# A change to a kernel

A Trainium2 kernel in raw Bass. Each change is traced through the code before it is run; then its result is given, and at the end why.

## The inputs

The reference program's inputs, by name, type and shape:

~~~text
x: float32 [8, 256, 128]
ctx_768: float32 [8, 256, 96]
L0_xattn_W_Q: float32 [128, 128]
L0_xattn_W_K: float32 [96, 128]
L0_xattn_W_V: float32 [96, 128]
L0_xattn_W_O: float32 [128, 128]
L0_xattn_ln_lat_g: float32 [128]
L0_xattn_ln_lat_b: float32 [128]
L0_xattn_ln_in_g: float32 [96]
L0_xattn_ln_in_b: float32 [96]
L0_ffn_W_r: float32 [128, 128]
L0_ffn_W_k: float32 [128, 128]
L0_ffn_W_v: float32 [128, 128]
L0_ffn_mu_r: float32 [128]
L0_ffn_mu_k: float32 [128]
L1_xattn_Wq: float32 [128, 128]
L1_xattn_bq: float32 [128]
L1_xattn_Wk: float32 [96, 128]
L1_xattn_bk: float32 [128]
L1_xattn_Wv: float32 [96, 128]
L1_xattn_bv: float32 [128]
L1_xattn_W1: float32 [128, 256]
L1_xattn_b1: float32 [256]
L1_xattn_W2: float32 [256, 128]
L1_xattn_b2: float32 [128]
L1_ffn_router_w: float32 [8, 128]
L1_ffn_w_gate: float32 [8, 256, 128]
L1_ffn_w_up: float32 [8, 256, 128]
L1_ffn_w_down: float32 [8, 128, 256]
L2_xattn_Wq: float32 [128, 128]
L2_xattn_bq: float32 [128]
L2_xattn_Wk: float32 [96, 128]
L2_xattn_bk: float32 [128]
L2_xattn_Wv: float32 [96, 128]
L2_xattn_bv: float32 [128]
L2_xattn_Wo: float32 [128, 128]
L2_xattn_bo: float32 [128]
L2_ffn_ln_g: float32 [128]
L2_ffn_ln_b: float32 [128]
L2_ffn_rW: float32 [128, 8]
L2_ffn_rb: float32 [8]
L2_ffn_W1: float32 [8, 128, 256]
L2_ffn_b1: float32 [8, 256]
L2_ffn_W2: float32 [8, 256, 128]
L2_ffn_b2: float32 [8, 128]
L3_xattn_ln1_g: float32 [128]
L3_xattn_ln1_b: float32 [128]
L3_xattn_ln2_g: float32 [96]
L3_xattn_ln2_b: float32 [96]
L3_xattn_Wq: float32 [128, 128]
L3_xattn_bq: float32 [128]
L3_xattn_Wk: float32 [96, 128]
L3_xattn_bk: float32 [128]
L3_xattn_Wv: float32 [96, 128]
L3_xattn_bv: float32 [128]
L3_xattn_Wo: float32 [128, 128]
L3_xattn_bo: float32 [128]
L3_ffn_gate_w: float32 [8, 128]
L3_ffn_w1: float32 [8, 128, 128]
L3_ffn_w2: float32 [8, 128, 128]
L3_ffn_w3: float32 [8, 128, 128]
L3_ffn_w1s: float32 [1, 128, 128]
L3_ffn_w2s: float32 [1, 128, 128]
L3_ffn_w3s: float32 [1, 128, 128]
~~~

## The kernel

This version passes the check below. Parts that the changes do not touch are left out, as marked.

~~~python
from contextlib import ExitStack
import concourse.bass as bass
from concourse import mybir
import numpy as np
F32 = mybir.dt.float32
BF16 = mybir.dt.bfloat16
ALU = mybir.AluOpType
ACT = mybir.ActivationFunctionType
AX = mybir.AxisListType.X
P = 128
B = 8
T = 256
D = 128
C = 96
NT = B * T // P
EPS = 1e-5
NBLK = 4
BLK = B * T // NBLK
BT = BLK // P
E = 8
HEADS = {"att0": 8, "att1": 16, "att2": 8}
SLOTS = {
    "att0": [(0, 0), (0, 1), (1, 0), (1, 1), (0, 2), (2, 0)],
    "att1": [(0, 0), (0, 1), (1, 0), (1, 1), (0, 2), (2, 0), (1, 2), (2, 1), (2, 2)],
    "att2": [(0, 0), (0, 1), (1, 0), (1, 1), (0, 2), (2, 0)],
}
TWO_ONES = float(np.array([0x3F803F80], np.uint32).view(np.float32)[0])
MAXROW = 96
PACKS = {
    "consts": [("ident", 128), ("index", 8)],
    "att0": [("wq", 128), ("wk", 128), ("wv", 128), ("xg", 1), ("xb", 1), ("cg", 1), ("cb", 1), ("wo", 128)],
    "ffn0": [("wr", 128), ("wk", 128), ("wv", 128), ("mur", 1), ("muk", 1)],
    "att1": [("wq", 128), ("wk", 128), ("wv", 128), ("bq", 1), ("bk", 1), ("bv", 256),
             ("w1", 256), ("b1", 2), ("w2", 256), ("bo", 128)],
    "moe1": [("router", 8), ("wg", 2048), ("wu", 2048), ("wd", 2048)],
# ... lines 36 to 40 left out
}
STAGES = [s for s in PACKS if s != "consts"]
ATT = ("att0", "att1", "att2")
FLOWS = {"att0": ("att0", "att1"), "att2": ("att2",)}
EARLY = ("att2", 0)
EARLY_BEATS = [(), (), (), (0, 1), (2, 3), (4, 5), (6,), (7,)]
MOE = ("moe1", "moe2", "moe3")
ROW_BEATS = {8: [1, 2, 3, 4, 4, 5, 5, 6], 16: [1 + u for u in range(16)]}
MAX_CHAIN = {8: (0, 2, 2), 16: (0, 3, 3)}
RING = 8
GROUP = 4
STRIP = P // GROUP
REGIONS = 2
COL_BEAT = {8: 3, 16: 6}
GROUP_LAG = 5
VALUE_BEAT = 4
NORM_BEAT = {8: 4, 16: 7}
PLACE_BEAT = {8: 5, 16: 7}
MIX_BEATS = {"stats": (5, 5), "rstd": (6, 6), "norm": (7, 10), "turn": (3, 5), "turned": (4, 6), "rk": (6, 10), "gate": (7, 11),
             "gated": (5, 6), "mixed": (6, 7)}
CHAIN = ("turn", "finish", "turn_o", "ot", "proj", "hid", "proj2", "residual")
CHAIN_BEATS = {8: (1, 2, 4, 5, 6, None, None, 7), 16: (1, 2, 4, 5, 6, 7, 9, 10)}
H = HEADS
PER_BATCH = {s: (1, 8) for s in ATT}
PER_MIX = {"ffn0": (1, 8)}
ALL_ATT = {s: (1, 8) for s in (*ATT, "att3")}
AT_ONCE = ("moe1", "moe2", "att3", "moe3")
GROUPS = (range(0, NT - BT), range(NT - BT, NT))
ROUTE_STEPS = {"moe1": 20, "moe2": 21, "moe3": 17}
NORM_GROUPS = {s: (2, 1) for s in AT_ONCE}
EVENTS = {
    "stats_taken": {**PER_BATCH, **NORM_GROUPS},
    "moments_ready": {**PER_BATCH, **NORM_GROUPS},
    "var_ready": {**PER_BATCH, **NORM_GROUPS},
    "rstd_ready": {**PER_BATCH, **NORM_GROUPS},
    "z_ready": {**PER_BATCH, **{s: (4, 1) for s in AT_ONCE}},
    "zt_psum": {**PER_BATCH, **{s: (4, 1) for s in AT_ONCE}, "att3": (8, 1)},
# ... lines 78 to 87 left out
    "proj_psum": ALL_ATT,
    "xb_ready": {s: (1, 8) for s in ("att1", "att2", "att3")},
    "qk0_ready": PER_BATCH, "qkrest_ready": PER_BATCH, "qk1_ready": PER_BATCH, "qk2_ready": PER_BATCH,
    "rows_psum": {s: (H[s], 8) for s in ATT},
    "max_done": {s: (H[s], 8) for s in ATT},
# ... lines 93 to 95 left out
    "maxt_ready": PER_BATCH,
    "cols_psum": {s: (H[s], 8) for s in ATT},
    "exp_ready": {s: (H[s], 8) for s in ATT},
    "av_done": {s: (H[s] // GROUP, 8) for s in ATT},
    "nd_ready": {s: (REGIONS, 8) for s in ATT},
    "nd_psum": PER_BATCH,
    "den_read": PER_BATCH,
    "hid_psum": {"att1": (1, 8)},
    "hid_ready": {"att1": (1, 8)},
    "mix_stats_taken": PER_MIX,
    "mix_moments_ready": PER_MIX,
# ... lines 107 to 142 left out
class Counts:
    def __init__(self):
        self.base = {}
        for name, stages in EVENTS.items():
            total = 0
            for s in STAGES:
                self.base[name, s] = total
                per, steps = stages.get(s, (0, 0))
                total += per * steps
    def done(self, name, stage, b, k=None):
        if stage == "att1" and isinstance(b, int) and b < 0:
            stage, b = "att0", b + B
        per, steps = EVENTS[name][stage]
        base = self.base[name, stage]
        k = per - 1 if k is None else k
        if isinstance(b, int):
            if b < 0 or (b == 0 and k < 0 and stage != "att1"):
                return base
            if b >= steps:
                return base + per * steps
        return b * per + (base + k + 1)
def build(nc, args, out):
    counts = Counts()
    done = counts.done
    with ExitStack() as ctx:
        def sb(name, shape, dt=F32):
            return ctx.enter_context(nc.sbuf_tensor(name, shape, dt))
        sem = {name: ctx.enter_context(nc.semaphore(name)) for name in EVENTS}
        loaded = {name: ctx.enter_context(nc.semaphore(f"loaded_{name}"))
                  for name in (*PACKS, "x0", "ctx0", "x", "ctx", "ctxt")}
        stack_in = [ctx.enter_context(nc.semaphore(f"stack_in{i}")) for i in range(3)]
        maxrow_in = [ctx.enter_context(nc.semaphore(f"maxrow_in{i}")) for i in range(3)]
        const_ready = ctx.enter_context(nc.semaphore("const_ready"))
        maxrow_ones = ctx.enter_context(nc.semaphore("maxrow_ones"))
        rows_padded = ctx.enter_context(nc.semaphore("rows_padded"))
        values_padded = ctx.enter_context(nc.semaphore("values_padded"))
        wt_out = ctx.enter_context(nc.semaphore("wt_out"))
        scale_in = [ctx.enter_context(nc.semaphore(f"scale_in{i}")) for i in range(2)]
        stored = ctx.enter_context(nc.semaphore("stored"))
        x_sb = sb("x_sb", [P, NT, D])
        ctx_sb = sb("ctx_sb", [P, NT, C])
        ctxt_sb = sb("ctxt_sb", [C, B * T])
        cols = {s: sum(n for _, n in PACKS[s]) for s in PACKS}
        pack = {s: sb(f"pack_{s}", [P, cols[s]]) for s in PACKS if s not in MOE}
        moe_pack = sb("pack_moe", [P, max(cols[s] for s in MOE)])
        for s in MOE:
            pack[s] = moe_pack
        def par(stage, name, rows=P):
            at = 0
            for n, w in PACKS[stage]:
                if n == name:
                    return pack[stage][0:rows, at:at + w]
                at += w
            raise KeyError(name)
# ... lines 197 to 208 left out
        qk_rest = sb("qk_rest", [P, 2, T])
        qk_parts = sb("qk_parts", [P, 6, T], BF16)
        values = {n: sb(f"values{n}", [P, 3, 2, n, STRIP]) for n in (8, 16)}
        stack = [sb(f"stack{i}", [P, 16, 2, T], BF16) for i in range(3)]
        negmax_of = [sb(f"negmax{i}", [P, 2, 16]) for i in range(2)]
        negmax = negmax_of[0]
# ... lines 215 to 230 left out
        ht = sb("ht", [P, 2, 2, BLK])
        late = stack[0][:, :, :, :].rearrange("p h a t -> p (h a t)").bitcast(F32).rearrange("p (n t) -> p n t", t=BLK)
        scale_sb, zs = late[:, 0:2, :], late[:, 2:4, :]
        mix_w = {n: sb(f"mix_w{n}", [P, 2, P]) for n in ("wk", "wr")}
# ... lines 235 to 246 left out
        scratch = nc.dram_tensor("weights_t", (E, B * T), F32, kind="Internal").ap()
        ps = ctx.enter_context(nc.psum_tensor("ps", [P, 8, 512], F32))
        TURN, SIDE = 4, 7
        AV, ND = 5, 6
        def sub_heads(s):
            return H[s] // (GROUP * REGIONS)
        def turned_view(s):
            return ps[:, ND, :].rearrange("p (t h w) -> p t h w", t=2, w=STRIP // sub_heads(s))
        def row_beats(s):
            return ROW_BEATS[H[s]]
        def max_chain(link):
            return lambda s: [row_beats(s)[-1] + MAX_CHAIN[H[s]]["split turn copy".split().index(link)]]
        def head_number(s, a, u):
            return B * sum(H[t] for t in ATT[:ATT.index(s)]) + a * H[s] + u
        def slot(s, a, u):
            return head_number(s, a, u) % RING
        def wait_ring(eng, s, a, u):
            g = head_number(s, a, u) - RING
            if g >= 0:
                eng.wait_ge(sem["av_done"], g // GROUP + 1)
        def buf(s, b):
            return (B * ATT.index(s) + b) % 3
        def batch_at(flow, g):
            stages = FLOWS[flow]
            last = B * len(stages)
            if g < 0:
                return stages[0], g
            return (stages[g // B], g % B) if g < last else (stages[-1], B + g - last)
        def steps_of(flow):
            last = B * len(FLOWS[flow])
            at = lambda g: batch_at(flow, g)
            for g in range(last + 4):
                p, m, a, d, n = (at(g - lag) for lag in (0, 1, 2, 3, -1))
                heads = max([H[s] for s, b in (m, a, d) if valid(b)], default=8)
                yield g - last, heads, p, m, a, d, n
        def heads_at(flow, tail):
            return next((step[1] for step in steps_of(flow) if step[0] == tail), 0)
        def due(flow, step, u, role, beats):
            tail, total = step[0], B * len(FLOWS[flow])
            lag, at = "pmad".index(role), 0
            for back in range(3):
                if back:
                    at += heads_at(flow, tail - back)
                s, b = batch_at(flow, tail + total - lag - back)
                if not valid(b):
                    continue
                for i, k in enumerate(beats(s)):
                    if k == at + u and (back == 0 and k < step[1] or back and at <= k):
                        yield s, b, i
        def group_beats(s):
            return [GROUP * j + COL_BEAT[H[s]] + GROUP_LAG for j in range(H[s] // GROUP)]
        def column_beats(s):
            return [COL_BEAT[H[s]] + u for u in range(H[s])]
        def chain(link):
            def beats(s):
                k = CHAIN_BEATS[H[s]][CHAIN.index(link)]
                return [] if k is None or (s != "att1" and link in ("hid", "proj2")) else [region_beats(s)[-1] + k - H[s]]
            return beats
        def region_beats(s):
            per = H[s] // GROUP // REGIONS
            return [k + 1 for k in group_beats(s)[per - 1::per]]
        def mix_step(flow, g):
            return [b if flow == "att0" and valid(b) else None for b in (g - 4, g - 5, g - 6)]
        def logits_at(s, tiles):
            bank = SIDE if tiles[0] in GROUPS[1] else 1 if s == "moe3" else 5
            return ps[:, bank, tiles[0] * E:(tiles[-1] + 1) * E]
        def turn_bank(s, i):
            return (0, 1, 0, 6)[i] if s in MOE else (6, SIDE, 6, 6)[i]
        def qk_bank(s, p):
            return 6 if s == EARLY[0] and p <= 1 else TURN
        def turn_event(s, i):
            return 4 if s == "att3" and i == 3 else i
        def context_event(i):
            return 4 + i if i else 3
        def wt_bank(s, i):
            return (2, 3, SIDE, SIDE)[i] if s == "moe3" else SIDE
        def mix_at(what, heads):
            return MIX_BEATS[what][heads == 16]
        def batch_before(s, b, back):
            n = B * ATT.index(s) + b - back
            return (ATT[n // B], n % B) if n >= 0 else None
        def valid(b):
            return 0 <= b < B
        def wait(eng, name, stage, b, k=None):
            value = done(name, stage, b, k)
            if isinstance(value, int) and value <= 0:
                return
            eng.wait_ge(sem[name], value)
        def before(stage):
            names = [s for s in STAGES if s != "ffn0"]
            return names[names.index(stage) - 1] if names.index(stage) else None
        def after(stage):
            return STAGES[STAGES.index(stage) + 1]
        def wait_x(eng, stage):
            prev = before(stage)
            if prev:
                eng.wait_ge(sem["x_updated"], done("x_updated", prev, 99))
        def uses(s, b):
            return [st for st in ATT for i in range(B)
                    if buf(st, i) == buf(s, b) and (ATT.index(st), i) <= (ATT.index(s), b)]
        def stack_total(s, b):
            return sum(16 * len(SLOTS[st]) for st in uses(s, b))
        def maxrow_total(s, b):
            return 16 * len(uses(s, b))
        block = ctx.enter_context(nc.Block())
        @block.sync
        def _(sp):
            xin = args["x"].rearrange("(n p) d -> p n d", p=P)
            cin = args["ctx"].rearrange("(n p) d -> p n d", p=P)
            sp.dma_start(x_sb[:, 0:2, :], xin[:, 0:2, :]).then_inc(loaded["x0"], 16)
            sp.dma_start(ctx_sb[:, 0:2, :], cin[:, 0:2, :]).then_inc(loaded["ctx0"], 16)
            for s in ("consts", "att0"):
                sp.dma_start(pack[s][:, :], args[s]).then_inc(loaded[s], 16)
            sp.dma_start(x_sb[:, 2:, :], xin[:, 2:, :]).then_inc(loaded["x"], 16)
            sp.dma_start(ctx_sb[:, 2:, :], cin[:, 2:, :]).then_inc(loaded["ctx"], 16)
            for s in ("ffn0", "att1"):
                sp.dma_start(pack[s][:, :], args[s]).then_inc(loaded[s], 16)
            sp.dma_start(ctxt_sb[:, :], args["ctxt"]).then_inc(loaded["ctxt"], 16)
            for s in ("moe1", "att2", "att3"):
                sp.dma_start(pack[s][:, 0:cols[s]], args[s]).then_inc(loaded[s], 16)
            for flow in FLOWS:
                for g, heads, (s, p), (sm, m), (sa, a), (sd, d), (sn, n) in steps_of(flow):
                    if valid(p):
                        nh, dh, i = H[s], D // H[s], buf(s, p)
                        if s == "att1" and p < 3:
                            sp.wait_ge(rows_padded, p + 1)
                        wait(sp, "cols_psum", s, p - 3)
                        for j, (qa, kc) in enumerate(SLOTS[s]):
                            if j == 0:
                                wait(sp, "qk0_ready", s, p)
                            if j == 1:
                                wait(sp, "qk1_ready", s, p)
                            if j == 4:
                                wait(sp, "qk2_ready", s, p)
                            sp.dma_start(stack[i][j * dh:(j + 1) * dh, 0:nh, :, :],
                                         qk_parts[:, qa:3 + kc + 1:3 + kc - qa, :]).then_inc(stack_in[i], 16)
                    if (s, p) == EARLY:
                        sp.wait_ge(sem["x_updated"], done("x_updated", "moe1", 99))
                        sp.dma_start(pack["moe2"][:, 0:cols["moe2"]], args["moe2"]).then_inc(loaded["moe2"], 16)
                    if valid(m):
                        wait(sp, "maxt_ready", sm, m)
                        wait(sp, "cols_psum", sm, m - 3)
                        i = buf(sm, m)
                        sp.dma_start(stack[i][MAXROW:MAXROW + 3, 0:H[sm], 0, :], maxt[0:3 * H[sm], :])\
                            .then_inc(maxrow_in[i], 16)
            sp.wait_ge(sem["x_updated"], done("x_updated", "moe2", 99))
            sp.dma_start(pack["moe3"][:, 0:cols["moe3"]], args["moe3"]).then_inc(loaded["moe3"], 16)
            def spread(first, last):
                at = slice(first * BLK, (last + 1) * BLK)
                wait(sp, "wt_ready", "moe3", 0, last)
                sp.dma_start(scratch[:, at], wt[:, at]).then_inc(wt_out, 16)
            spread(0, NBLK - 2)
            sp.wait_ge(wt_out, 16)
            def store(blk):
                wait(sp, "x_updated", "moe3", blk)
                sp.dma_start(out.rearrange("(n p) d -> p n d", p=P)[:, blk * BT:(blk + 1) * BT, :],
                             x_sb[:, blk * BT:(blk + 1) * BT, :]).then_inc(stored, 16)
# ... lines 404 to 419 left out
        def _(dve):
# ... lines 421 to 425 left out
            def take_stats(s, n, context):
                if n < 2 and s == "att0":
                    dve.wait_ge(loaded["x" if n else "x0"], 16)
                    dve.wait_ge(loaded["ctx" if n else "ctx0"], 16)
                if n == 0 and s == "att2":
                    wait(dve, "x_updated", before(s), NBLK - 2, E - 1)
                if s == "att1":
                    wait(dve, "mixed", "ffn0", n)
                wait(dve, "rstd_ready", s, n - 1)
# ... lines 435 to 457 left out
            def stats_all(s, g, tiles):
                if tiles[-1] == NT - 1:
                    wait_x(dve, s)
                elif before(s) in MOE:
                    wait(dve, "x_updated", before(s), tiles[-1] // BT, E - 1)
                else:
                    wait(dve, "x_updated", before(s), tiles[-1] // 2)
                wait(dve, "rstd_ready", before(s), 99)
                for t in tiles:
                    last = dve.bn_stats(stats[:, t, :], x_sb[:, t, :])
                last.then_inc(sem["stats_taken"], 1)
                moments_all(s, g, tiles)
            def moments_all(s, g, tiles):
                wait(dve, "stats_taken", s, 0, g)
                for t in tiles:
                    last = dve.bn_aggr(moments[:, t, :], stats[:, t, :])
                last.then_inc(sem["moments_ready"], 1)
            def apply_all(s, g, tiles):
                wait(dve, "moments_ready", s, 0, g)
                wait(dve, "rstd_ready", s, 0, g)
                wait(dve, "zt_psum", before(s), 99)
                for t in tiles:
                    last = dve.tensor_scalar(z[:, t, :], x_sb[:, t, :], moments[:, t, 0:1], rstd[:, 0, t:t + 1],
                                             ALU.subtract, ALU.mult)
                    if t % 4 == 3:
                        last.then_inc(sem["z_ready"], 1)
            def plus_norm(s, g):
                tiles = GROUPS[g]
                wait(dve, "zt_psum", s, 0, tiles[-1] // BT)
                for t in tiles:
                    last = dve.tensor_scalar(z[:, t, :], x_sb[:, t, :], moments[:, t, 0:1], rstd[:, 1, t:t + 1],
                                             ALU.subtract, ALU.mult)
                last.then_inc(sem["x_plus"], 1)
                wait(dve, "x_plus", s, 0, g)
                for t in range(tiles[0], tiles[-1], BT):
                    last = dve.tensor_tensor(x_sb[:, t:t + BT, :], x_sb[:, t:t + BT, :], z[:, t:t + BT, :], ALU.add)
            def finish(s, d):
                nh, dh = H[s], D // H[s]
                wait(dve, "nd_psum", s, d)
                dve.reciprocal(rden[:, :, 0:nh], turned_view(s)[:, :, :, dh]).then_inc(sem["den_read"], 1)
                wait(dve, "den_read", s, d)
                wait(dve, "ot_psum", s, d - 1)
                dve.tensor_tensor(o[:, :, :].rearrange("p t (h c) -> p t h c", h=nh), turned_view(s)[:, :, :, 0:dh],
                                  rden[:, :, 0:nh].unsqueeze(3).to_broadcast([P, 2, nh, dh]), ALU.mult)\
                    .then_inc(sem["o_ready"], 1)
            def residual(s, d):
                bias = s != "att0"
                wait(dve, "proj_psum", s, d)
                if bias:
                    wait(dve, "xb_ready", s, d)
                base = xb[:, :, :] if bias else x_sb[:, 2 * d:2 * d + 2, :]
                dve.tensor_tensor(x_sb[:, 2 * d:2 * d + 2, :],
                                  ps[:, ND, 2 * D:4 * D].rearrange("p (t c) -> p t c", t=2), base, ALU.add)\
                    .then_inc(sem["x_updated"], 1)
            def place_values(s, p):
                nh, dh = H[s], D // H[s]
                wait(dve, "v_psum", s, p)
                wait(dve, "av_done", s, p - 3)
                dve.wait_ge(values_padded, 3)
                vp = ps[:, SIDE, 0:2 * D].rearrange("p (t h c) -> p t h c", t=2, h=nh)
                n, w = sub_heads(s), STRIP // sub_heads(s)
                to = values[nh][:, buf(s, p), :, :, :]
                wide = "p t (r i j) c -> p (t r) i j c"
                if n > 1:
                    bv = par(s, "bv").rearrange("p (t r i j c) -> p (t r) i j c", t=2, r=REGIONS, i=n, j=GROUP)
                    for i in range(n):
                        last = dve.tensor_tensor(to.rearrange(wide, i=n, j=GROUP)[:, :, i, :, i * w:i * w + dh],
                                                 vp.rearrange(wide, i=n, j=GROUP)[:, :, i, :, :], bv[:, :, i, :, :], ALU.add)
                elif s != "att0":
                    bv = par(s, "bv").rearrange("p (h c) -> p h c", h=nh).unsqueeze(1).to_broadcast([P, 2, nh, dh])
                    last = dve.tensor_tensor(to[:, :, :, 0:dh], vp, bv, ALU.add)
                else:
                    last = dve.tensor_copy(to[:, :, :, 0:dh], vp)
                last.then_inc(sem["v_ready"], 1)
            def beat(flow, step, u):
                tail, heads, (s, p), (sm, m), (sa, a), (sd, d), (sn, n) = step
                total, nxt = B * len(FLOWS[flow]), after(FLOWS[flow][-1])
                f, f1, f2 = mix_step(flow, tail + total)
                if u == 0 and valid(n):
                    take_stats(sn, n, sn == "att0")
                if u == mix_at("stats", heads) and f is not None:
                    mix_take_stats(f)
                for st, b, h in due(flow, step, u, "m", row_beats):
                    wait(dve, "rows_psum", st, b, h)
                    if h == 0:
                        before_b = batch_before(st, b, 2)
                        wait(dve, "max_ready", *before_b) if before_b else None
                    dve.tensor_reduce(negmax_of[b % 2][:, :, h:h + 1].rearrange("p t h -> p (t h)"),
                                      ps[:, h % 2, :].rearrange("p (t k) -> p t k", t=2),
                                      AX, ALU.max, negate=True).then_inc(sem["max_done"], 1)
                for st, b, _ in due(flow, step, u, "d", chain("finish")):
                    finish(st, b)
                if valid(p) and u == 1:
                    wait(dve, "qk_ready", s, p)
                    if total + tail > 0 or flow == "att2":
                        prev_s, prev_b = (s, p - 1) if p else (ATT[ATT.index(s) - 1], B - 1)
                        dve.wait_ge(stack_in[buf(prev_s, prev_b)], stack_total(prev_s, prev_b))
                    dve.tensor_copy(qk_parts[:, 0:6:3, :], qk[:, :, :]).then_inc(sem["qk0_ready"], 1)
                if f is not None and u == mix_at("norm", heads):
                    mix_apply_norm(f)
                if valid(p) and u == PLACE_BEAT[heads]:
                    place_values(s, p)
                if f2 is not None and u == mix_at("gated", heads):
                    wait(dve, "val_ready", "ffn0", f2)
                    wait(dve, "mixed", "ffn0", f2 - 1)
                    wait(dve, "gate_ready", "ffn0", f2)
                    dve.scalar_tensor_tensor(out=gv, in0=tanh, scalar=1.0, in1=val, op0=ALU.add, op1=ALU.mult)\
                        .then_inc(sem["gated"], 1)
                for st, b, _ in due(flow, step, u, "d", chain("residual")):
                    residual(st, b)
                if valid(n) and u == NORM_BEAT[heads]:
                    apply_norm(sn, n, sn == "att0")
                if tail == 1 and u == 6:
                    stats_all(nxt, 0, GROUPS[0])
                if tail == 2 and u == 1:
                    apply_all(nxt, 0, GROUPS[0])
            def attention(flow):
# ... lines 575 to 577 left out
                if (first, 0) != EARLY:
                    take_stats(first, 0, first == "att0")
                    apply_norm(first, 0, first == "att0")
                total = B * len(FLOWS[flow])
                for step in steps_of(flow):
                    tail, heads, (s, p), (sm, m), (sa, a), (sd, d), (sn, n) = step
# ... lines 584 to 590 left out
            def mix_take_stats(f):
                s = "ffn0"
                wait(dve, "x_updated", "att0", f)
                wait(dve, "mix_rstd_ready", s, f - 1)
                for t in range(2):
                    last = dve.bn_stats(mix_stats[:, t, :], x_sb[:, 2 * f + t, :])
                last.then_inc(sem["mix_stats_taken"], 1)
                wait(dve, "mix_stats_taken", s, f)
                for t in range(2):
                    last = dve.bn_aggr(mix_moments[:, t, :], mix_stats[:, t, :])
                last.then_inc(sem["mix_moments_ready"], 1)
            def mix_apply_norm(f):
                s = "ffn0"
                wait(dve, "mix_rstd_ready", s, f)
                wait(dve, "mix_moments_ready", s, f)
                wait(dve, "mix_zt_psum", s, f - 1)
                for t in range(2):
                    last = dve.tensor_scalar(z[:, 2 + t, :], x_sb[:, 2 * f + t, :], mix_moments[:, t, 0:1],
                                             mix_rstd[:, t:t + 1], ALU.subtract, ALU.mult)
                last.then_inc(sem["mix_z_ready"], 1)
            def scale_mix_weights():
                dve.wait_ge(loaded["ffn0"], 16)
                for n, mu in (("wk", "muk"), ("wr", "mur")):
                    last = dve.tensor_scalar(mix_w[n][:, 1, :], par("ffn0", n), par("ffn0", mu), None, ALU.mult)
                last.then_inc(sem["mix_scaled"], 1)
                wait(dve, "mix_scaled", "ffn0", 0, 0)
                for n in ("wk", "wr"):
                    last = dve.tensor_tensor(mix_w[n][:, 0, :], par("ffn0", n), mix_w[n][:, 1, :], ALU.subtract)
                last.then_inc(sem["mix_scaled"], 1)
# ... lines 620 to 666 left out
            def router_of(s, g):
                ts = slice(GROUPS[g][0], GROUPS[g][-1] + 1)
                n = len(GROUPS[g])
                def chain(ins):
                    k = steps_taken.get(s, 0)
                    ins.then_inc(sem["route_steps"], 1)
                    wait(dve, "route_steps", s, 0, k)
                    steps_taken[s] = k + 1
                def over(a):
                    return a.unsqueeze(2).to_broadcast([P, n, E])
                return (chain, over, index8.unsqueeze(1).to_broadcast([P, n, E]), lg[:, ts, :],
                        [r[:, ts, :] for r in rt], [r[:, ts] for r in rs], weights[:, ts, :])
            def route_logits(s, g):
                chain, over, idx, lgg, rtg, rsg, wg = router_of(s, g)
                lp = logits_at(s, GROUPS[g]).rearrange("p (n e) -> p n e", e=E)
                wait(dve, "logits_psum", s, 0, g)
                if s == "moe2":
                    rb = par(s, "rb").unsqueeze(1).to_broadcast([P, len(GROUPS[g]), E])
                    chain(dve.tensor_tensor(lgg, lp, rb, ALU.add))
                else:
                    chain(dve.tensor_copy(lgg, lp))
                chain(dve.tensor_reduce(rsg[0], lgg, AX, ALU.max))
                dve.tensor_tensor(rtg[0], lgg, over(rsg[0]), ALU.subtract).then_inc(sem["route_exp_in"], 1)
# ... lines 690 to 720 left out
            def add_bias_of_block(i):
                s = "moe2"
                wait(dve, "bias_psum", s, 0, i)
                wait(dve, "x_updated", s, 0, i + 2)
                xs = x_sb[:, i * BT:(i + 1) * BT, :]
                dve.tensor_tensor(xs, xs, ps[:, 6, :].rearrange("p (t c) -> p t c", t=BT), ALU.add)\
                    .then_inc(sem["bias_added"], 1)
                wait(dve, "bias_added", s, 0, i)
            def beside_first_block(s, e):
                if e == 1:
                    if s == "moe2":
                        plus_norm(s, 1)
                    route_logits(s, 1)
                if e == 3:
                    route_pick(s, 1)
                if e == 4:
                    route_weights(s, 1)
                if s == "moe2" and e >= 4:
                    add_bias_of_block(e - 4)
            def mul_h(s, blk, i):
                wait(dve, "gate_done", s, blk, i)
                wait(dve, "y_psum", s, blk, i - 2)
                dve.tensor_tensor(ht[:, i % 2, 0, :], ps[:, 2 * (i % 2) + 1, :], gated[:, i % 2, :], ALU.mult)\
                    .then_inc(sem["h_ready"], 1)
            def add_y(s, blk, e):
                wait(dve, "y_psum", s, blk, e)
                wait(dve, "x_updated", s, blk, e - 1)
                for t in range(BT):
                    xt = x_sb[:, bass.ds(blk * BT + t, 1), :].rearrange("p a d -> p (a d)")
                    w = weights[:, bass.ds(blk * BT + t, 1), e:e + 1].rearrange("p a d -> p (a d)")
                    last = dve.scalar_tensor_tensor(out=xt, in0=ps[:, 4 + e % 2, t * D:(t + 1) * D],
                                                    scalar=w, in1=xt, op0=ALU.mult, op1=ALU.add)
                last.then_inc(sem["x_updated"], 1)
            def beside_last_block(e):
                first = EARLY[0]
                if e == 0:
                    dve.wait_ge(loaded[first], 16)
                    take_stats(first, 0, False)
                if e == 1:
                    apply_norm(first, 0, False)
                for u in EARLY_BEATS[e]:
                    beat(first, next(steps_of(first)), u)
# ... lines 763 to 832 left out
        def _(pool):
# ... lines 834 to 862 left out
            def add_bias(s, d):
                wait(pool, "mixed", "ffn0", 99) if s == "att1" and d == B - 1 else None
                wait(pool, "x_updated", s, d - 1)
                bo = par(s, "bo").unsqueeze(1).to_broadcast([P, 2, D])
                pool.tensor_tensor(xb[:, :, :], x_sb[:, 2 * d:2 * d + 2, :], bo, ALU.add).then_inc(sem["xb_ready"], 1)
            def split_max(s, m):
                nh = H[s]
                wait(pool, "max_done", s, m)
                wait(pool, "maxt_psum", s, m - 1)
                parts = [negmax_parts[:, :, j * nh:(j + 1) * nh] for j in range(3)]
                whole, rest = negmax_of[m % 2][:, :, 0:nh], negmax_rest[:, :, 0:nh]
                pool.tensor_copy(parts[0], whole).then_inc(sem["max_split"], 1)
                wait(pool, "max_split", s, m, 0)
                pool.tensor_tensor(rest, whole, parts[0], ALU.subtract).then_inc(sem["max_split"], 1)
                wait(pool, "max_split", s, m, 1)
                pool.tensor_copy(parts[1], rest).then_inc(sem["max_split"], 1)
                wait(pool, "max_split", s, m, 2)
                pool.tensor_tensor(parts[2], rest, parts[1], ALU.subtract).then_inc(sem["max_ready"], 1)
            def pad_values():
                for nh in values:
                    to = values[nh][:, :, :, :, :].rearrange("p b t h c -> p (b t) h c")
                    pool.memset(to, 0.0).then_inc(values_padded, 1)
                pool.wait_ge(values_padded, 2)
                for s in ("att0", "att1"):
                    n, dh = sub_heads(s), D // H[s]
                    for i in range(n):
                        for b in range(3):
                            to = values[H[s]][:, b, :, :, :].rearrange("p t (r i j) c -> p (t r) i j c", i=n, j=GROUP)
                            at = i * (STRIP // n) + dh
                            last = pool.memset(to[:, :, i, :, at:at + 1], 1.0)
                last.then_inc(values_padded, 1)
            def attention(flow):
# ... lines 895 to 897 left out
                pad_values() if first == "att0" else None
                total = B * len(FLOWS[flow])
                for tail, heads, (s, p), (sm, m), (sa, a), (sd, d), (sn, n) in steps_of(flow):
                    f, f1, f2 = mix_step(flow, tail + total)
                    if valid(d) and d == 0:
                        pool.wait_ge(loaded[sd], 16)
                    for u in range(heads):
# ... lines 905 to 911 left out
                            wait(pool, "mix_var_ready", "ffn0", f)
                            pool.tensor_tensor(mix_rstd[:, :], mix_var[:, :], neghalf[:, 0, 0:2], ALU.pow)\
                                .then_inc(sem["mix_rstd_ready"], 1)
                        if u == 1 and valid(p):
                            wait(pool, "qk0_ready", s, p)
                            pool.tensor_tensor(qk_rest[:, :, :], qk[:, :, :], qk_parts[:, 0:6:3, :], ALU.subtract)\
                                .then_inc(sem["qkrest_ready"], 1)
                        if u == 2 and valid(p):
                            wait(pool, "qkrest_ready", s, p)
                            pool.tensor_copy(qk_parts[:, 1:6:3, :], qk_rest[:, :, :]).then_inc(sem["qk1_ready"], 1)
                            wait(pool, "qk1_ready", s, p)
                            pool.tensor_tensor(qk_parts[:, 2:6:3, :], qk_rest[:, :, :], qk_parts[:, 1:6:3, :],
                                               ALU.subtract).then_inc(sem["qk2_ready"], 1)
                        if u == 3 and valid(d) and sd != "att0":
                            add_bias(sd, d)
                        if u == 5 and valid(p) and s == "att1" and p < 3:
                            wait(pool, "cols_psum", s, p - 3)
                            pool.memset(stack[buf(s, p)][0:MAXROW, 0:8, 1, :].bitcast(F32), 0.0).then_inc(rows_padded, 1)
                        for st, b, _ in due(flow, (tail, heads), u, "m", max_chain("split")):
                            split_max(st, b)
                        if u == mix_at("mixed", heads) and f2 is not None:
                            wait(pool, "gated", "ffn0", f2)
                            xs = x_sb[:, 2 * f2:2 * f2 + 2, :]
                            pool.tensor_tensor(xs, xs, gv.rearrange("p (t c) -> p t c", t=2), ALU.add)\
                                .then_inc(sem["mixed"], 1)
                    if tail == 1:
                        make_rstd_all(nxt, 0, GROUPS[0])
                    if f1 is not None:
                        wait(pool, "gate_ready", "ffn0", f1)
                        wait(pool, "val_psum", "ffn0", f1 - 1)
                        pool.tensor_tensor(kact, krelu, krelu, ALU.mult).then_inc(sem["kact_ready"], 1)
            for s in STAGES:
                if s in FLOWS:
                    attention(s)
                if s in ("ffn0", *ATT):
                    continue
                pool.wait_ge(loaded[s], 16)
# ... lines 949 to 957 left out
        def _(act):
            act.wait_ge(const_ready, 1)
            def copy_turned(s, p):
                wait(act, "zt_psum", s, p)
                wait(act, "qk_psum", s, p - 1)
                dst = zt[:, 0, 1:1 + T]
                if s == "att0":
                    wait(act, "v_psum", s, p - 1)
                    nc.scalar.activation(dst, ps[:, TURN, 0:T], ACT.Identity, bias=par(s, "xb"), scale=par(s, "xg"))
                    last = nc.scalar.activation(ct[:, 0, :], ps[0:C, TURN, T:2 * T], ACT.Identity, bias=par(s, "cb", C),
                                                scale=par(s, "cg", C))
                else:
                    last = nc.scalar.activation(dst, ps[:, qk_bank(s, p), 0:T], ACT.Copy)
                last.then_inc(sem["zt_ready"], 1)
# ... lines 972 to 984 left out
            def fill_stacks(i):
                rows = stack[i][64:MAXROW, 8:16, :, :].rearrange("p h a t -> p (h a t)").bitcast(F32)
                nc.scalar.activation(rows, zt[64:MAXROW, 0, 0:1].to_broadcast([MAXROW - 64, 8 * T]), ACT.Copy)
                ones = stack[i][MAXROW:MAXROW + 3, :, 1, :].bitcast(F32)
                half = neghalf[MAXROW:MAXROW + 3, 0, 0:1].unsqueeze(2).to_broadcast([3, 16, T // 2])
                nc.scalar.activation(ones, half, ACT.Copy, scale=-2.0 * TWO_ONES).then_inc(maxrow_ones, 1)
            def beat(flow, step, u):
                tail, heads, (s, p), (sm, m), (sa, a), (sd, d), (sn, n) = step
                total, nxt = B * len(FLOWS[flow]), after(FLOWS[flow][-1])
                f, f1, f2 = mix_step(flow, tail + total)
                if tail == 2 and u == 4:
# ... lines 996 to 1014 left out
                for st, b, h in due(flow, step, u, "a", column_beats):
                    i = slot(st, b, h)
                    scale = float(D // H[st]) ** -0.5
                    wait(act, "cols_psum", st, b, h)
                    wait_ring(act, st, b, h)
                    nc.scalar.activation(exps[:, i, :], ps[:, 2 + h % 2, :], ACT.Exp, scale=scale)\
# ... lines 1021 to 1070 left out
            def copy_max(s, m):
                wait(act, "maxt_psum", s, m)
                if (s, m) != ("att0", 0):
                    prev_s, prev_b = (s, m - 1) if m else (ATT[ATT.index(s) - 1], B - 1)
                    act.wait_ge(maxrow_in[buf(prev_s, prev_b)], maxrow_total(prev_s, prev_b))
                rows = 3 * H[s]
                nc.scalar.activation(maxt[0:rows, :], ps[0:rows, SIDE, T:T + T // 2].bitcast(BF16), ACT.Copy)\
                    .then_inc(sem["maxt_ready"], 1)
            def route_exp(s, g):
                ts = slice(GROUPS[g][0], GROUPS[g][-1] + 1)
                wait(act, "route_exp_in", s, 0, g)
                nc.scalar.activation(lg[:, ts, :], rt[0][:, ts, :], ACT.Exp).then_inc(sem["route_exp"], 1)
            def copy_weights(s, i):
                wait(act, "wt_psum", s, 0, i)
                nc.scalar.activation(wt[:, i * BLK:(i + 1) * BLK], ps[0:E, wt_bank(s, i), :], ACT.Copy)\
                    .then_inc(sem["wt_ready"], 1)
# ... lines 1087 to 1142 left out
            def beside_last_block(e):
                first = EARLY[0]
                if e == 2:
                    act.wait_ge(loaded[first], 16)
                    copy_turned(first, 0)
                for u in EARLY_BEATS[e]:
                    beat(first, next(steps_of(first)), u)
                if e == E - 1:
                    copy_turned(first, 1)
# ... lines 1152 to 1195 left out
        def _(pe):
            pe.wait_ge(const_ready, 1)
            def turn(s, p):
                wait(pe, "z_ready", s, p)
                for t in range(2):
                    last = pe.transpose(ps[:, qk_bank(s, p), t * P:(t + 1) * P], z[:, t, :], ident)
                if s == "att0":
                    for t in range(2):
                        last = pe.transpose(ps[0:C, TURN, T + t * P:T + (t + 1) * P], ctx_sb[:, 2 * p + t, :], ident)
                last.then_inc(sem["zt_psum"], 1)
            def turn_all(s, chunks=range(4)):
                for i in chunks:
                    wait(pe, "z_ready", s, 0, i)
                    if i == 2:
                        wait(pe, "zt_ready", s, 0, 0)
                    for t in range(4):
                        last = pe.transpose(ps[:, turn_bank(s, i), t * P:(t + 1) * P], z[:, 4 * i + t, :], ident)
                    last.then_inc(sem["zt_psum"], 1)
            def logits(s, g):
                pe.wait_ge(loaded[s], 16)
                wait(pe, "zt_ready", s, 0, GROUPS[g][-1] // 4)
                for t in GROUPS[g]:
                    last = pe.matmul(logits_at(s, [t]), zt[:, t // 2, 1 + (t % 2) * P:1 + (t % 2 + 1) * P],
                                     par(s, "router"), start=True, stop=True)
                last.then_inc(sem["logits_psum"], 1)
            def turn_weights(s, i):
                wait(pe, "weights_ready", s, 0, 0 if i < NBLK - 1 else 1)
                if i and wt_bank(s, i) == wt_bank(s, i - 1):
                    wait(pe, "wt_ready", s, 0, i - 1)
                for t in range(BT):
                    last = pe.transpose(ps[0:E, wt_bank(s, i), t * P:(t + 1) * P], weights[:, i * BT + t, :], ident)
                last.then_inc(sem["wt_psum"], 1)
            def biases(s, i):
                wait(pe, "wt_ready", s, 0, i)
                wait(pe, "bias_added", s, 0, i - 1) if i else wait(pe, "zt_ready", s, 0)
                for t in range(BT):
                    last = pe.matmul(ps[:, 6, t * D:(t + 1) * D], wt[:, (i * BT + t) * P:(i * BT + t + 1) * P],
                                     par(s, "b2", E), start=True, stop=True)
                last.then_inc(sem["bias_psum"], 1)
# ... lines 1235 to 1250 left out
                    biases(s, e - 4)
                if s == "moe3" and e == 5:
                    turn_weights(s, NBLK - 1)
            def turn_o(s, d, bank):
                wait(pe, "o_ready", s, d)
                for t in range(2):
                    last = pe.transpose(ps[:, bank, t * P:(t + 1) * P], o[:, t, :], ident)
                last.then_inc(sem["ot_psum"], 1)
            def project_o(s, d, bank, at=0):
                wait(pe, "ot_ready", s, d)
                for t in range(2):
                    last = pe.matmul(ps[:, bank, at + t * D:at + (t + 1) * D], ot[:, t * P:(t + 1) * P], par(s, "wo"),
                                     start=True, stop=True)
                last.then_inc(sem["proj_psum"], 1)
            def rows(s, m, h):
                st = stack[buf(s, m)]
                if h == 0:
                    pe.wait_ge(stack_in[buf(s, m)], stack_total(s, m))
                wait(pe, "max_done", s, m, h - 2)
                for t in range(2):
                    last = pe.matmul(ps[:, h % 2, t * T:(t + 1) * T], st[0:MAXROW, h, 0, t * P:(t + 1) * P],
                                     st[0:MAXROW, h, 1, :], start=True, stop=True)
                last.then_inc(sem["rows_psum"], 1)
            def columns(s, a, h):
                st = stack[buf(s, a)]
                if h == 0:
                    pe.wait_ge(maxrow_in[buf(s, a)], maxrow_total(s, a))
                    pe.wait_ge(maxrow_ones, min(a + 1, 3) if s == "att0" else 3)
                wait(pe, "exp_ready", s, a, h - 2)
                for t in range(2):
                    last = pe.matmul(ps[:, 2 + h % 2, t * T:(t + 1) * T], st[0:MAXROW + 3, h, 1, t * P:(t + 1) * P],
                                     st[0:MAXROW + 3, h, 0, :], start=True, stop=True)
                last.then_inc(sem["cols_psum"], 1)
            def averages(s, a, j):
                nh, n = H[s], sub_heads(s)
                r, i = j // n, j % n
                if j == 0:
# ... lines 1288 to 1291 left out
                for kt in range(2):
                    for k in range(GROUP):
                        u = GROUP * j + k
                        last = pe.matmul(ps[STRIP * k:STRIP * (k + 1), AV, r * T:(r + 1) * T],
                                         values[nh][:, buf(s, a), kt, u, :],
                                         exps[:, slot(s, a, u), kt * T:(kt + 1) * T],
                                         start=(i == 0 and kt == 0 and r == 0), stop=(i == n - 1 and kt == 1),
                                         skip_group_check=True)
                last.then_inc(sem["av_done"], 1)
            def turn_max(s, m):
                wait(pe, "max_ready", s, m)
                rows_of = 3 * H[s]
                for t in range(2):
                    last = pe.transpose(ps[0:rows_of, SIDE, T + t * 64:T + (t + 1) * 64].bitcast(BF16),
                                        negmax_parts[:, t, 0:rows_of], ident16[:, :])
                last.then_inc(sem["maxt_psum"], 1)
            def turn_averages(s, d):
                wait(pe, "nd_ready", s, d)
                wait(pe, "x_updated", s, d - 1)
                for t in range(2):
                    for r in range(REGIONS):
                        at = t * 2 * P + r * P
                        last = pe.transpose(ps[:, ND, at:at + P], nd[:, r, t * P:(t + 1) * P], ident)
                last.then_inc(sem["nd_psum"], 1)
            def beat(flow, step, u):
                tail, heads, (s, p), (sm, m), (sa, a), (sd, d), (sn, n) = step
                total, nxt = B * len(FLOWS[flow]), after(FLOWS[flow][-1])
                f, f1, f2 = mix_step(flow, tail + total)
                kv = ct[:, 0, :] if s == "att0" else ctxt_sb[:, p % B * T:(p % B + 1) * T]
# ... lines 1321 to 1324 left out
                if u == 0 and valid(p):
                    wait(pe, "zt_ready", s, p)
                    wait(pe, "hid_ready", sd, d - 1) if sd == "att1" and valid(d - 1) else None
                    pe.matmul(ps[:, qk_bank(s, p), 0:T], par(s, "wq"), zt[:, 0, 1:1 + T], start=True, stop=True)
                    pe.matmul(ps[:, qk_bank(s, p), T:2 * T], par(s, "wk", C), kv, start=True, stop=True)\
# ... lines 1330 to 1423 left out
                def turn_context(i):
                    wait(pe, "zt_ready", s, 0, context_event(i - 1) if i else 1)
                    for t in range(4):
                        last = pe.transpose(ps[0:C, 7, t * P:(t + 1) * P], ctx_sb[:, 4 * i + t, :], ident)
                    last.then_inc(sem["zt_psum"], 1)
# ... lines 1429 to 1495 left out
            def beside_last_block(e):
                first = EARLY[0]
                if e == 2:
                    pe.wait_ge(loaded[first], 16)
                    turn(first, 0)
                for u in EARLY_BEATS[e]:
                    beat(first, next(steps_of(first)), u)
                if e == E - 1:
                    wait(pe, "qk_ready", first, 0)
                    turn(first, 1)
# ... lines 1506 to 1584 left out
def columns(inputs):
    f = {k: np.asarray(a) for k, a in inputs.items()}
    def col(v):
        return v[:, None]
    def row(v):
        return np.broadcast_to(v[None, :], (P, v.shape[0]))
    def heads_last(w, s):
        return w.reshape(w.shape[0], H[s], D // H[s]).transpose(0, 2, 1).reshape(w.shape[0], D)
    def averages_order(s):
        n = H[s] // (GROUP * REGIONS)
        rows = np.arange(D).reshape(REGIONS, n, GROUP, D // H[s])
        return rows.transpose(0, 2, 1, 3).reshape(D)
    def att(s, name, bias=True):
        q, k = f[name + "Wq"], f[name + "Wk"]
        one = {"wq": q, "wk": k, "wv": f[name + "Wv"]}
        if s in H:
            one["wq"], one["wk"] = heads_last(q, s), heads_last(k, s)
        bq, bk = f[name + "bq"], f[name + "bk"]
        if s in H:
            bq, bk = heads_last(bq[None], s)[0], heads_last(bk[None], s)[0]
        one.update(bq=col(bq), bk=col(bk), bv=row(f[name + "bv"]))
        return one
# ... lines 1607 to 1616 left out
    got["att1"] = {**att("att1", n), "bv": np.tile(row(f[n + "bv"]), (1, 2)), "w1": f[n + "W1"][averages_order("att1")], "b1": f[n + "b1"].reshape(2, P).T,
# ... lines 1618 to 1645 left out
def kernel(**inputs):
# ... lines 1647 to 1649 left out
    ctx = np.asarray(inputs["ctx_768"]).reshape(B * T, C)
# ... lines 1651 to 1653 left out
    args = {k[3:]: nc.dram_tensor(k, a.shape, mybir.dt.from_np(a.dtype), kind="ExternalInput").ap()
            for k, a in arrays.items()}
    out = nc.dram_tensor("out", (B * T, D), F32, kind="ExternalOutput").ap()
# ... lines 1657 to 1660 left out
~~~

## The check

Each version is built for the chip and then run in the instruction-level simulator with its race detector on. The run must end, and the outputs must be finite and agree with the reference within bounds. A version can fail by a data race, a semaphore race, a deadlock, NaN or inf, wrong values, a read of memory that it has not written, or a refusal by the build. The simulator fills memory that was never written with NaN and refuses most reads of bytes that still belong to an earlier tile.

## Change 1, to the kernel above

~~~diff
--- before.py
+++ after.py
@@ -56,6 +56,7 @@
 VALUE_BEAT = 4
 NORM_BEAT = {8: 4, 16: 7}
 PLACE_BEAT = {8: 5, 16: 7}
+STACK_BEAT = {8: 3, 16: 6}
 MIX_BEATS = {"stats": (5, 5), "rstd": (6, 6), "norm": (7, 10), "turn": (3, 5), "turned": (4, 6), "rk": (6, 10), "gate": (7, 11),
              "gated": (5, 6), "mixed": (6, 7)}
 CHAIN = ("turn", "finish", "turn_o", "ot", "proj", "hid", "proj2", "residual")
@@ -171,6 +172,7 @@
         loaded = {name: ctx.enter_context(nc.semaphore(f"loaded_{name}"))
                   for name in (*PACKS, "x0", "ctx0", "x", "ctx", "ctxt")}
         stack_in = [ctx.enter_context(nc.semaphore(f"stack_in{i}")) for i in range(3)]
+        stack_rest_in = [ctx.enter_context(nc.semaphore(f"stack_rest_in{i}")) for i in range(3)]
         maxrow_in = [ctx.enter_context(nc.semaphore(f"maxrow_in{i}")) for i in range(3)]
         const_ready = ctx.enter_context(nc.semaphore("const_ready"))
         maxrow_ones = ctx.enter_context(nc.semaphore("maxrow_ones"))
@@ -345,9 +347,15 @@
             return [st for st in ATT for i in range(B)
                     if buf(st, i) == buf(s, b) and (ATT.index(st), i) <= (ATT.index(s), b)]
         def stack_total(s, b):
-            return sum(16 * len(SLOTS[st]) for st in uses(s, b))
+            return sum(16 * 4 for st in uses(s, b))
+        def stack_rest_total(s, b):
+            return sum(16 * (len(SLOTS[st]) - 4) for st in uses(s, b))
         def maxrow_total(s, b):
             return 16 * len(uses(s, b))
+        def stack_slot(eng, s, p, j, landed):
+            (qa, kc), i, n, dh = SLOTS[s][j], buf(s, p), len(SLOTS[s]), D // H[s]
+            eng.dma_start(stack[i][j:j + n * (dh - 1) + 1:n, 0:H[s], :, :],
+                          qk_parts[:, qa:3 + kc + 1:3 + kc - qa, :]).then_inc(landed[i], 16)
         block = ctx.enter_context(nc.Block())
         @block.sync
         def _(sp):
@@ -367,19 +375,14 @@
             for flow in FLOWS:
                 for g, heads, (s, p), (sm, m), (sa, a), (sd, d), (sn, n) in steps_of(flow):
                     if valid(p):
-                        nh, dh, i = H[s], D // H[s], buf(s, p)
                         if s == "att1" and p < 3:
                             sp.wait_ge(rows_padded, p + 1)
                         wait(sp, "cols_psum", s, p - 3)
-                        for j, (qa, kc) in enumerate(SLOTS[s]):
-                            if j == 0:
-                                wait(sp, "qk0_ready", s, p)
-                            if j == 1:
-                                wait(sp, "qk1_ready", s, p)
-                            if j == 4:
-                                wait(sp, "qk2_ready", s, p)
-                            sp.dma_start(stack[i][j * dh:(j + 1) * dh, 0:nh, :, :],
-                                         qk_parts[:, qa:3 + kc + 1:3 + kc - qa, :]).then_inc(stack_in[i], 16)
+                        wait(sp, "qk0_ready", s, p)
+                        stack_slot(sp, s, p, 0, stack_in)
+                        wait(sp, "qk1_ready", s, p)
+                        for j in range(1, 4):
+                            stack_slot(sp, s, p, j, stack_in)
                     if (s, p) == EARLY:
                         sp.wait_ge(sem["x_updated"], done("x_updated", "moe1", 99))
                         sp.dma_start(pack["moe2"][:, 0:cols["moe2"]], args["moe2"]).then_inc(loaded["moe2"], 16)
@@ -552,6 +555,7 @@
                     if total + tail > 0 or flow == "att2":
                         prev_s, prev_b = (s, p - 1) if p else (ATT[ATT.index(s) - 1], B - 1)
                         dve.wait_ge(stack_in[buf(prev_s, prev_b)], stack_total(prev_s, prev_b))
+                        dve.wait_ge(stack_rest_in[buf(prev_s, prev_b)], stack_rest_total(prev_s, prev_b))
                     dve.tensor_copy(qk_parts[:, 0:6:3, :], qk[:, :, :]).then_inc(sem["qk0_ready"], 1)
                 if f is not None and u == mix_at("norm", heads):
                     mix_apply_norm(f)
@@ -927,6 +931,13 @@
                         if u == 5 and valid(p) and s == "att1" and p < 3:
                             wait(pool, "cols_psum", s, p - 3)
                             pool.memset(stack[buf(s, p)][0:MAXROW, 0:8, 1, :].bitcast(F32), 0.0).then_inc(rows_padded, 1)
+                        if valid(p) and u == STACK_BEAT[H[s]]:
+                            wait(pool, "qk2_ready", s, p)
+                            wait(pool, "cols_psum", s, p - 3)
+                            if s == "att1" and p < 3:
+                                pool.wait_ge(rows_padded, p + 1)
+                            for j in range(4, len(SLOTS[s])):
+                                stack_slot(pool, s, p, j, stack_rest_in)
                         for st, b, _ in due(flow, (tail, heads), u, "m", max_chain("split")):
                             split_max(st, b)
                         if u == mix_at("mixed", heads) and f2 is not None:
@@ -1266,6 +1277,7 @@
                 st = stack[buf(s, m)]
                 if h == 0:
                     pe.wait_ge(stack_in[buf(s, m)], stack_total(s, m))
+                    pe.wait_ge(stack_rest_in[buf(s, m)], stack_rest_total(s, m))
                 wait(pe, "max_done", s, m, h - 2)
                 for t in range(2):
                     last = pe.matmul(ps[:, h % 2, t * T:(t + 1) * T], st[0:MAXROW, h, 0, t * P:(t + 1) * P],
~~~

### Trace

1. The hunks in order.
 - `STACK_BEAT = {8: 3, 16: 6}` is a new beat number.
 - `stack_rest_in` adds three semaphores.
 - `stack_total` becomes 64 per use; `stack_rest_total` is 16·(len−4) per use; `stack_slot` issues one DMA with destination rows `j:j + n*(dh-1)+1:n`.
 - SP now issues slots 0..3 only, without a `qk2_ready` wait.
 - DVE adds a `stack_rest_in` wait before it rewrites `qk_parts[:, 0:6:3, :]`.
 - Pool issues slots 4.. at `u == STACK_BEAT[H[s]]`.
 - PE `rows` adds a wait on `stack_rest_in`.

2. Destination rows. att0 has H=8, dh=16, n=6: slot 0 takes 0,6,..,90 (slice 0:91:6), and slot 5 takes 5,..,95 (5:96:6). That is 16 rows each, 96 in all, disjoint. att1 has H=16, dh=8, n=9: slot 0 is 0:64:9 (8 rows) and slot 8 is 8:72:9, ending at row 71. The old layout also filled 0:96 and 0:72. The slices fill the same row set exactly.

3. Does the interleaving alter a product? The source partition is c·H+h (`heads_last`), and the destination walks c, h, part, t, so slot j of channel c goes to row j+n·c, with query part at index 0 and key part at index 1. Both operands of `rows` and of `columns` contract over the same rows, and each row holds a matching pair. Only the order of summation changes.

4. Is a partition step of 6 or 9 legal? The one-row step is demanded of compute engines. For DMA, the Trainium skill (DMA page) says the partition comes from dim 0 only, and only later dims that step partitions mis-address. Here the step is in dim 0. The source keeps all 128 partitions in dim 0. No cast occurs, since both sides are BF16, and Pool DMA reads SBUF, not PSUM. The operands are legal.

5. Source readiness on SP. Slot 0 (0,0) reads parts 0 and 3, after `qk0_ready`. Slots 1..3 are (0,1), (1,0), (1,1), reading parts among 0,1,3,4, after `qk1_ready`. No part 2 or 5 is read, so dropping `qk2_ready` on SP exposes nothing here.

6. Source readiness on Pool. Slot 4 (0,2) slices 0:6:5, parts 0 and 5; slot 5 (2,0) slices 2:4:1, parts 2 and 3. att1 adds (1,2): 1,5; (2,1): 2,4; (2,2): 2,5. Pool waits `qk0_ready` at u=1, `qk1_ready` at u=2, and `qk2_ready` just before the DMAs. The last wait covers its own writer's completion, rather than relying on queue order.

7. Can the next batch overwrite `qk_parts` while Pool's DMAs still read? DVE at u=1 of batch p waits both totals of batch p−1, then raises `qk0_ready`. Pool writes parts 1,4,2,5 of batch p only after that `qk0_ready`. For att2 batch 0 the predecessor is (att1, 7), and the condition `flow == "att2"` includes the wait. Batch 0 of att0 has no predecessor. Covered.

8. Semaphore values. Buffer 0 in att0 serves batches 0,3,6: `stack_in` reaches 64,128,192; `stack_rest_in` 32,64,96. att1 batch 1 has index 9, buffer 0: 256 and 96+80=176. Middle att1 batch 4: 320 and 256. att2 batch 7 is index 23, buffer 2, and `uses` sums att0 2,5; att1 0,3,6; att2 1,4,7. That is 8 uses: 512 and 2·32+3·80+3·32=400. Pool issues 2, 5, 2 DMAs in those stages, matching.

9. Can an increment of a later use satisfy an earlier wait? The next use of a buffer is three batches on, and both issuers first wait `cols_psum` of p−3. Columns follow rows on PE, and rows waited both full totals. Each semaphore has a single issuing queue. The full total is always awaited, so no partial sum is mistaken.

10. Write-after-read on the stack. Pool waits `cols_psum` with p−3: att1 p=0 maps to att0 batch 5, while att2 p=0 returns base, all of att1. Rows reads of that buffer precede those columns on PE, whose matmuls complete in program order. The maxrow DMA writes rows 96:99, which no slot touches.

11. Padding. For att1 p<3 Pool zeroes rows 0:96, heads 0:8, index 1 at u=5, and the stack DMAs wait `rows_padded` p+1. Pool's slots are at u=6, after that memset in its own program, and also wait for it. SP slots wait too. `fill_stacks` covers rows 64:96 of heads 8:16; it raises `maxrow_ones`, which columns of att0 batch 2 onward await at 3, and att1 stacks wait for columns of batch 5 or later. The rows 64..71 now shared by several slots stay ordered.

12. Is the beat always reached? For att1 p=0, m, a and d are att0, so heads is 8; `STACK_BEAT[16]` is 6, below 8. In 16-head steps 6 is reached, and att0 and att2 use 3. All 24 batches are issued once.

13. Could Pool's blocking wait form a cycle? With H=8 columns run at beats 3..10; the last of batch p−3 is at beat 2 of the current step, before Pool's beat 3. With H=16 they run at 6..21, ending at beat 5, before beat 6. At att1 p=0, d is att0 5, ending at beat 2. At p=1 it is att0 6, again beat 2; at p=2 att0 7 finished at beats 3..10 of step 9.

14. Do those columns need Pool work that stands later? Split for H=8 is at beat 6, turned at beat 8, i.e. the next step's beat 0. For H=16 split falls at beat 16, the next step's beat 0, before Pool's beat 6, and turn at 19, beat 3. `add_bias` at u=3 is coded before the stack DMAs. DVE's wait at u=1 is for DMAs issued in Pool's preceding step. SP needs `rows_padded` from u=5, ahead of u=6. No cycle appears in the printed lines.

15. Early att2 batch 0. DVE and PE run its beats beside moe1's last block; Pool reaches it in `attention("att2")`. Rows of batch 0 wait in the next step. Its buffer is 16%3=1, so the `late` view in stack[0] is not touched. The first to touch it is batch 2, gated by the same `qk0_ready` chain.

16. Left out: parts of `attention`, `beat` and `kernel`, so an unseen wait on `stack_in` or the set-up of descriptor space cannot be inspected. Each Pool DMA makes at most 16·8·2=256 or 8·16·2=256 runs, at most 1280 per batch for five, small counts.

17. Weighing: no fault was found. The riskiest new access is Pool's DMA reading `qk_parts` while the next batch overwrites it, closed by `dve.wait_ge(stack_rest_in[...], stack_rest_total(...))`. The next risk is the in-order Pool wait on `cols_psum`, closed by the beat numbers. The forecast is a pass.

Verdict before the run: it passes the check (chance of passing: 84 in 100).

### Result

The version passed the check. It also gave the right result on a Trainium2 chip.

## Why change 1 passed

A near version deadlocked:

~~~text
DeadlockException: Deadlock detected!
simulate(): machine quiescent with 9 timeline(s) still parked — deadlock:
  Core 0: PL waits for an instruction of its own.
  The program has branches, so an instruction said to be still to come may never run.
  Core 0: PL is stuck at I-3972 (DMACopy, kernel.py:357): rows_padded (Sem198) is 0 and must be >= 1. PL I-3978 (Memset, kernel.py:933) would add 1, but comes 5 instructions after this wait, on the same engine; 2 more instructions would add to it.
[cut]
~~~

From that version to this one:

~~~diff
--- before.py
+++ after.py
@@ -932,5 +932,5 @@
                             wait(pool, "cols_psum", s, p - 3)
                             pool.memset(stack[buf(s, p)][0:MAXROW, 0:8, 1, :].bitcast(F32), 0.0).then_inc(rows_padded, 1)
-                        if u == STACK_BEAT[heads] and valid(p):
+                        if valid(p) and u == STACK_BEAT[H[s]]:
                             wait(pool, "qk2_ready", s, p)
                             wait(pool, "cols_psum", s, p - 3)
~~~

The tightest place is Pool at att1 batch 0. Pool both zeroes the stack rows, raising `rows_padded` at `u == 5`, and issues the rest of the stack DMAs behind `pool.wait_ge(rows_padded, p + 1)`. The increment must therefore stand earlier in Pool's own program.

In that step m, a and d are att0 batches 7, 6 and 5, so `heads` is 8, while `H[s]` is 16. `u == STACK_BEAT[H[s]]` gives beat 6. That comes after the memset and still lies inside `range(heads)`, which ends at 7.

The near version used `STACK_BEAT[heads]`, which is beat 3. Pool then waits for `rows_padded` to reach 1 before it reaches its own memset at beat 5. The message names this pair: DMACopy I-3972 stuck with `rows_padded` at 0, and Memset I-3978 later on the same engine. The "2 more instructions" fit the memsets of batches 1 and 2.

The deciding rule, an engine cannot pass a wait whose only increments stand later in its own program, comes from the message and the code. The passing kernel before the change had this wait on SP only, so Pool never waited for its own `rows_padded`. The chip run confirms the result of this version; no chip run of the near version is shown.

The trace in hindsight. Steps 11 and 12 decided it: Pool's DMAs stand "at u=6, after that memset in its own program", and beat 6 is "below 8" even where `heads` is 8. Step 13 adds that the awaited columns end by beat 2 or 5. 

Step 17 ranks the overwrite of `qk_parts` first and the `cols_psum` wait second. The near run shows that the `rows_padded` order, closed in step 11, was the narrow one.

Step 15 rests partly on left-out lines: who uses the `late` view of `stack[0]` is not printed, so "gated by the same `qk0_ready` chain" is not proved there. Step 16 names left-out parts of `attention`, `beat` and `kernel`. The pass settles both doubts for the simulated run, and the correct chip result supports it.

To carry over. When DMAs move onto an engine that itself raises a semaphore they wait for, compare the beat of the wait with the beat of the increment in every step, above all where stages of different head counts overlap and `heads` differs from `H[s]`.
